# A change to a kernel

A Trainium2 kernel in raw Bass. Each change is traced through the code before it is run; then its result is given, and at the end why.

## The inputs

From the reference program:

~~~python
kernel_name = 'mk_gnn_resnorm_d4_gnn_r8_589de8'
~~~

The reference program's inputs, by name, type and shape:

~~~text
x: float32 [6250, 128]
src: int32 [206250]
dst: int32 [206250]
edge_weight: float32 [206250]
edge_weight1: float32 [206250, 1]
L0_gnn_query_kernel: float32 [128, 128]
L0_gnn_query_bias: float32 [128]
L0_gnn_key_kernel: float32 [128, 128]
L0_gnn_key_bias: float32 [128]
L0_gnn_kernel: float32 [128, 128]
L0_gnn_bias: float32 [128]
L1_gnn_theta_w: float32 [128, 128]
L1_gnn_phi_w: float32 [128, 128]
L1_gnn_fc1_w: float32 [128, 128]
L1_gnn_bn0_g: float32 [128]
L1_gnn_bn0_b: float32 [128]
L1_gnn_bn1_g: float32 [128]
L1_gnn_bn1_b: float32 [128]
L2_gnn_W: float32 [128, 128]
L2_gnn_b: float32 [128]
L2_gnn_gamma: float32 [128]
L2_gnn_beta: float32 [128]
L3_gnn_W1: float32 [128, 128]
L3_gnn_b1: float32 [128]
L3_gnn_W2: float32 [128, 128]
L3_gnn_b2: float32 [128]
~~~

## The kernel

This version passes the check below. Parts that the changes do not touch are left out, as marked.

~~~python
from contextlib import ExitStack
import concourse.bass as bass
from concourse import mybir
F32 = mybir.dt.float32
BF16 = mybir.dt.bfloat16
I32 = mybir.dt.int32
I16 = mybir.dt.int16
U32 = mybir.dt.uint32
U8 = mybir.dt.uint8
ALU = mybir.AluOpType
ACT = mybir.ActivationFunctionType
AX = mybir.AxisListType.X
P = 128
# ... lines 14 to 16 left out
G = 4
GE = G * P
# ... lines 19 to 26 left out
        self.NB1 = (self.NB + 2) // 2 * 2
# ... lines 28 to 43 left out
        self.eng, self.sem, self.n = eng, sem, 0
# ... lines 45 to 65 left out
    def sb(name, cols, dt=F32, parts=P):
        return ctx.enter_context(nc.sbuf_tensor(name, [parts, cols], dt))
    def ps(name, cols, dt=F32):
        return ctx.enter_context(nc.psum_tensor(name, [P, cols], dt))
    def sem(name, own=False):
        if own:
            return k["sems"].ctx.enter_context(nc.semaphore(name))
        taken.append(k["sems"].take(name))
        return taken[-1]
    ctx.push(lambda et, ev, tb: None if et else (k["sems"].hand_back(taken) if taken else None))
    return sb, ps, sem
def phase_constants(nc, s, x_in, k):
    with ExitStack() as ctx:
        sb, ps, sem = scope(nc, ctx, k)
# ... lines 80 to 84 left out
        with nc.Block() as block:
# ... lines 86 to 92 left out
            def _(dve):
# ... lines 94 to 99 left out
                c.go(nc.vector.tensor_copy(k["iota_2"][:, :], f2[:, :]))
# ... lines 101 to 109 left out
                c.go(nc.vector.tensor_scalar(k["before"][:, 3 * P:], ff[:, :], col, None, ALU.is_lt))
                c.step(nc.vector.tensor_scalar(k["after"][:, :], ff[:, :], col, None, ALU.is_gt))
# ... lines 112 to 123 left out
def phase_sort_input(nc, s, z, k, a, key_in, other_in, weight_in, tag):
    with ExitStack() as ctx:
        sb, ps, sem = scope(nc, ctx, k)
# ... lines 127 to 159 left out
        with nc.Block() as block:
# ... lines 161 to 188 left out
            def _(dve):
# ... lines 190 to 235 left out
                if not z.LT:
                    dve.wait_ge(nxt_in, 16)
                    c.step(nc.vector.tensor_tensor(nxt[:, :], nxt[:, :], kf[:, :], ALU.is_lt))
                    nc.vector.tensor_reduce(bad[:, :], nxt[:, :], AX, ALU.add).then_inc(bad_made, 1)
# ... lines 240 to 259 left out
def one_hot(nc, k, out, n, values, t0):
    return nc.vector.tensor_tensor(out[:, :].rearrange("p (v t) -> p v t", t=8),
                                   k["iota_8"][:, 0:8 * n].rearrange("p (v t) -> p v t", t=8),
                                   values[:, bass.ds(t0, 8)].unsqueeze(1).broadcast_to([P, n, 8]), ALU.is_equal)
def of_tile(t, j):
    return t[:, :].rearrange("p (v t) -> p v t", t=8)[:, :, j]
class Histogram:
    def __init__(self, nc, s, k, a, sb, ps, sem, tag):
# ... lines 268 to 271 left out
        self.made = [sem(f"onehot_made{u}") for u in range(2)]
# ... lines 273 to 277 left out
    def vector_half(self, dve, i, u):
# ... lines 279 to 281 left out
        one_hot(self.nc, self.k, self.hi1[u], self.s.NB1, self.a["hi"], t0).then_inc(self.made[u], 1)
# ... lines 283 to 289 left out
    def tensor_half(self, pe, i, u):
        pe.wait_ge(self.made[u], i)
# ... lines 292 to 297 left out
def phase_block_counts(nc, s, z, k, a, tag):
    NB1, W = s.NB1, 16 * s.NB1
    with ExitStack() as ctx:
        sb, ps, sem = scope(nc, ctx, k)
        R = range(2)
# ... lines 303 to 305 left out
        made, used = [sem(f"bc_made{u}") for u in R], [sem(f"bc_used{u}") for u in R]
        ready, done, out = sem("bc_ready"), sem("bc_done"), sem("bc_out")
        n = z.TT // 16
        iota = k["iota_8"][:, 0:8 * NB1].rearrange("p (v t) -> p v t", t=8).unsqueeze(1).broadcast_to([P, 2, NB1, 8])
        def hot(u, t0):
            return nc.vector.tensor_tensor(hi1[u][:, :].rearrange("p (m v t) -> p m v t", m=2, t=8), iota,
                                           a["hi"][:, bass.ds(t0, 16)].rearrange("p (m t) -> p m t", t=8).unsqueeze(2)
                                           .broadcast_to([P, 2, NB1, 8]), ALU.is_equal).then_inc(made[u], 1)
# ... lines 314 to 317 left out
        with nc.Block() as block:
            @block.vector
            def _(dve):
# ... lines 321 to 325 left out
                with dve.Fori(0, n // 2) as i:
                    for u in R:
                        dve.wait_ge(used[u], i + 1)
                        hot(u, (i * 2 + u) * 16)
                for u in range(n % 2):
                    dve.wait_ge(used[u], n // 2 + 1)
                    hot(u, (n - 1) * 16)
                dve.wait_ge(done, 1)
                nc.vector.tensor_reduce(a["in_block"][:, :], tot[:, :].rearrange("p (b t) -> p b t", t=8), AX, ALU.add).then_inc(out, 1)
# ... lines 335 to 337 left out
            def _(pe):
                pe.wait_ge(ready, 2)
                nc.tensor.matmul(tot[:, :], zero_b[:, 0:P], zero_b[:, :], start=True, stop=False)
                with pe.Fori(0, n // 2) as i:
                    for u in R:
                        pe.wait_ge(made[u], i + 1)
                        add(u)
                for u in range(n % 2):
                    pe.wait_ge(made[u], n // 2 + 1)
# ... lines 347 to 374 left out
def phase_offsets(nc, s, z, k, a, L, tag):
    with ExitStack() as ctx:
        sb, ps, sem = scope(nc, ctx, k)
        NB1 = s.NB1
# ... lines 379 to 390 left out
        with nc.Block() as block:
# ... lines 392 to 402 left out
                nc.tensor.matmul(p1[:, NB1:2 * NB1], k["after"][:, :], a["counts"][:, :], start=True, stop=True).then_inc(sums, 1)
# ... lines 404 to 409 left out
            def _(dve):
# ... lines 411 to 431 left out
                if not z.LT:
# ... lines 433 to 445 left out
                    for n, (b0, b1) in enumerate(block_shares(s)):
                        c.step(nc.vector.tensor_reduce(m[:, n:n + 1], run[:, b0:b1], AX, ALU.add))
# ... lines 448 to 450 left out
                for q in range(z.GC):
                    c.step(nc.vector.tensor_scalar(m[:, 0:s.NB], gend[:, 0:s.NB], gid[:, q:q + 1], None, ALU.is_le))
                    c.step(nc.vector.tensor_reduce(gb[:, q:q + 1], m[:, 0:s.NB], AX, ALU.add))
# ... lines 454 to 459 left out
def phase_positions(nc, s, z, k, a, tag, counted=None):
    with ExitStack() as ctx:
        sb, ps, sem = scope(nc, ctx, k)
        tally = Histogram(nc, s, k, counted, sb, ps, sem, tag + "c") if counted else None
        NB1 = s.NB1
# ... lines 465 to 470 left out
        sel, base = [sb(f"sel{h}" + tag, 4 * NB1) for h in range(2)], [sb(f"base{h}" + tag, 4) for h in range(2)]
# ... lines 472 to 479 left out
        S = {n: [sem(f"{n}{h}") for h in lots] for n in ("krow_in", "oh_turned", "oh_copied", "looked", "counted", "summed", "pos_ready", "ranked")}
        made = [sem(f"q_made{u}") for u in range(2)]
# ... lines 482 to 488 left out
        with nc.Block() as block:
            @block.sync
            def _(sp):
                with if_needed(sp), sp.Fori(1, n + 2) as i:
                    for h in lots:
                        sp.wait_ge(S["ranked"][h], i)
# ... lines 495 to 497 left out
            def _(dve):
                def build(i, u):
                    t0 = (i - 1) * 16 + u * 8
                    for h in (2 * u, 2 * u + 1):
                        dve.wait_ge(S["looked"][h], i)
                    one_hot(nc, k, lo1[u], P, a["lo"], t0)
                    one_hot(nc, k, hi1[u], NB1, a["hi"], t0).then_inc(made[u], 1)
                    for h in (2 * u, 2 * u + 1):
                        dve.wait_ge(S["krow_in"][h], i * 16)
                        for j in range(4):
                            t = t0 + (h % 2) * 4 + j
                            last = nc.vector.scalar_tensor_tensor(
                                out=same[h][:, j * 4 * P:(j * 4 + j + 1) * P], in0=krow[h][:, 0:(j + 1) * P],
                                scalar=a["key"][:, bass.ds(t, 1)], in1=k["before"][:, (3 - j) * P:],
                                op0=ALU.is_equal, op1=ALU.mult, accum_out=rank[h][:, j:j + 1])
                        last.then_inc(S["ranked"][h], 1)
                def select(i, h):
# ... lines 515 to 519 left out
                    nc.vector.tensor_tensor(sel[v][:, :].rearrange("p (j b) -> p j b", j=4), look[v][:, :].rearrange("p (j b) -> p j b", j=4),
                                            hi1[h // 2][:, :].rearrange("p (b t) -> p t b", t=8)[:, v * 4:v * 4 + 4, :], ALU.mult
                                            ).then_inc(S["summed"][h], 1)
                def total(i, h):
                    v = h % 2
                    dve.wait_ge(S["summed"][h], i * 3 - 2)
                    nc.vector.tensor_reduce(base[v][:, :], sel[v][:, :].rearrange("p (j b) -> p j b", j=4), AX, ALU.add
                                            ).then_inc(S["summed"][h], 1)
                def add_rank(i, h):
                    v = h % 2
                    dve.wait_ge(S["summed"][h], i * 3 - 1)
                    dve.wait_ge(S["ranked"][h], i + 1)
# ... lines 532 to 538 left out
                with if_needed(dve):
                    for h in lots:
                        dve.sem_inc(S["ranked"][h], 1)
# ... lines 542 to 544 left out
                    build(1, 0)
                    build(1, 1)
                    if counted:
                        tally.vector_start(dve)
                    with dve.Fori(1, n + 1) as i:
                        for u in range(2):
# ... lines 551 to 554 left out
                            total(i, h0)
                            select(i, h1)
                            add_rank(i, h0)
                            total(i, h1)
# ... lines 559 to 561 left out
                            build(i + 1, u)
# ... lines 563 to 582 left out
            def _(pe):
                with if_needed(pe):
                    if counted:
                        tally.tensor_start()
                    with pe.Fori(1, n + 1) as i:
                        for h in lots:
                            u, v = h // 2, h % 2
                            pe.wait_ge(made[u], i)
# ... lines 591 to 620 left out
def phase_lists(nc, s, z, k, a, L, tag):
    with ExitStack() as ctx:
        sb, ps, sem = scope(nc, ctx, k)
# ... lines 624 to 629 left out
        with nc.Block() as block:
# ... lines 631 to 673 left out
            def _(dve):
# ... lines 675 to 678 left out
                c.step(nc.vector.tensor_tensor(pgj(L["place"]), r4[:, :, :, 0], base[:, :].unsqueeze(2).broadcast_to([P, z.NGS, G]),
# ... lines 680 to 695 left out
    def sb(name, cols, dt=F32, parts=P):
        return ctx.enter_context(nc.sbuf_tensor(name + tag, [parts, cols], dt))
# ... lines 698 to 707 left out
def pair_hot(nc, out, iota, n, values, pairs):
    return nc.vector.tensor_tensor(out.rearrange("p (q v t) -> p q v t", q=pairs, t=2),
                                   iota[:, 0:2 * n].rearrange("p (v t) -> p v t", t=2).unsqueeze(1).broadcast_to([P, pairs, n, 2]),
                                   values.rearrange("p (q t) -> p q t", t=2).unsqueeze(2).broadcast_to([P, pairs, n, 2]), ALU.is_equal)
def of_pair(out, n, j):
    return out.rearrange("p (q v t) -> p q v t", v=n, t=2)[:, j // 2, :, j % 2]
# ... lines 714 to 723 left out
        def sb(name, cols, dt=F32, parts=P):
            return ctx.enter_context(nc.sbuf_tensor(name, [parts, cols], dt))
# ... lines 726 to 751 left out
    return ((rounds_of(eng, L, z) + 1) >> 1).with_bounds(min_val=1, max_val=z.NGS // (2 * U))
def phase_bucket_ranks(nc, s, z, k, a, L, B, T):
    C = z.NGS * G
    NB1, FQ, R = s.NB1, FIELDS, 4
    with ExitStack() as ctx:
        sb, ps, sem = scope(nc, ctx, k)
        si, hi_i, lo_i = sb("bk_si", C, I32), sb("bk_hi", C, I32), sb("bk_lo", C, I32)
        sh, pre, eq = sb("bk_sh", C + 32, BF16), sb("bk_pre", C), sb("bk_eq", C)
# ... lines 760 to 775 stand in the diff
        def gq(t, q):
            return t[:, 0:C].rearrange("p (g q t) -> p g q t", q=2, t=2)[:, :, q, :]
        with nc.Block() as block:
            @block.vector
            def _(dve):
                c = Chain(dve, step)
                n = double_rounds(dve, L, z)
                c.step(nc.vector.tensor_copy(si[:, :], L["gather"][:, 0:C]))
                c.go(nc.vector.tensor_single_scalar(hi_i[:, :], si[:, :], 7, ALU.arith_shift_right))
                c.step(nc.vector.tensor_single_scalar(lo_i[:, :], si[:, :], P - 1, ALU.bitwise_and))
                c.go(nc.vector.tensor_copy(sh[:, 0:C], hi_i[:, :]))
                c.go(nc.vector.memset(sh[:, C:], 0.0))
                c.go(nc.vector.memset(same[:, 0:1], 0.0))
                c.go(nc.vector.tensor_tensor(same[:, 1:], a["gblock"][:, 1:], a["gblock"][:, 0:z.NGS - 1], ALU.is_equal))
                c.go(nc.vector.tensor_copy(after_b[:, :], k["after"][:, :]))
                c.go(nc.vector.tensor_copy(ones_b[:, :], k["ones"][:, :]))
                c.go(nc.vector.memset(crow[0][:, :], 0.0))
# ... lines 793 to 800 stand in the diff
                    dve.wait_ge(counted[u % 2], 4 * i + u // 2 * 2 + 2)
                    for g in range(2):
                        if g == 0:
                            prev = ro[(u - 1) % R][:, 3 * NB1:4 * NB1]
                        else:
                            prev = ro[u][:, NB1:2 * NB1]
                            dve.wait_ge(folded[u], 2 * i + 1)
                        nc.vector.scalar_tensor_tensor(
                            out=ro[u][:, g * 2 * NB1:(g + 1) * 2 * NB1].rearrange("p (c b) -> p c b", c=2),
# ... lines 810 to 828 stand in the diff
                    c.step(nc.vector.tensor_tensor(gj(eq)[:, :, d:], gj(sh)[:, :, d:], gj(sh)[:, :, 0:G - d], ALU.is_equal))
                    c.step(nc.vector.tensor_tensor(gj(pre)[:, :, d:], gj(pre)[:, :, d:], gj(eq)[:, :, d:], ALU.add))
                for q in range(2):
                    c.go(nc.vector.tensor_scalar(f5[:, :, q, 0, :], gq(lo_i, q), 1.0, None, ALU.add))
                    c.go(nc.vector.tensor_scalar(f5[:, :, q, 1, :], gq(L["place"], q), 1.0, None, ALU.add))
                    c.step(nc.vector.tensor_copy(f5[:, :, q, 2, :], gq(L["weight"], q)))
                    c.step(nc.vector.tensor_tensor(gq(rest, q), gq(L["weight"], q), f5[:, :, q, 2, :], ALU.subtract))
                    c.step(nc.vector.tensor_copy(f5[:, :, q, 3, :], gq(rest, q)))
# ... lines 837 to 854 stand in the diff
                c.step(nc.vector.tensor_single_scalar(lo_i[:, :], si[:, :], P - 1, ALU.bitwise_and))
                c.go(nc.vector.tensor_copy(T["slot"][:, 0:C], lo_i[:, :]))
                c.go(nc.vector.tensor_copy(rest[:, :], hi_i[:, :]))
                dve.wait_ge(step, c.n)
                c.step(nc.vector.scalar_tensor_tensor(out=T["key"][:, 0:C], in0=rest[:, :], scalar=64.0, in1=sh[:, 0:C],
                                                      op0=ALU.mult, op1=ALU.add))
            @block.tensor
            def _(pe):
# ... lines 863 to 875 stand in the diff
                eng.sem_inc(counted[e], 8)
                eng.wait_ge(cleared, 2)
                with eng.Fori(1, n + 1) as i:
                    for u in range(e, R, 2):
                        bs = [eng.value_load(L["block"][0:1, bass.ds((i - 1) * 8 + u * 2 + g, 1)], min_val=0, max_val=s.NB) for g in range(2)]
                        eng.wait_ge(folded[u], 2 * i + 2)
                        for g in range(2):
                            eng.wait_ge(counted[e], 4 * i + 4 + u // 2 * 2 + g)
                            eng.sem_inc(count_go[e], 1)
                            copy(crow[e][:, bass.ds(bs[g] * NB1, NB1)], ro[u][0:1, (2 * g + 1) * NB1:(2 * g + 2) * NB1]).then_inc(counted[e], 1)
# ... lines 886 to 897 left out
def phase_bucket_tables(nc, s, z, k, a, L, B, T, kept):
    NB1, OV, XC = s.NB1, B.OV, B.XC
    F = 1 + OV
    with ExitStack() as ctx:
        sb, ps, sem = scope(nc, ctx, k)
# ... lines 903 to 919 left out
        def by_db(t):
            return t[:, :].unsqueeze(1).broadcast_to([P, XC, NB1])
        def x3(t):
            return t[:, :].rearrange("p (c b) -> p c b", b=NB1)
        with nc.Block() as block:
# ... lines 925 to 929 left out
            def _(dve):
# ... lines 931 to 939 left out
                c.step(nc.vector.tensor_reduce(q1[:, :], ov[:, :], AX, ALU.max))
                c.step(nc.vector.tensor_scalar(keep[:, :], few[:, :], -1.0, 1.0, ALU.mult, ALU.add))
                c.step(nc.vector.tensor_tensor(vals[:, 0:1], q1[:, :], keep[:, :], ALU.mult))
                for q in range(OV):
                    v = vals[:, 1 + q:2 + q]
                    c.step(nc.vector.tensor_scalar(m[:, :], inc[:, :], float(q), None, ALU.is_le))
                    c.step(nc.vector.tensor_reduce(blk[:, q:q + 1], m[:, :], AX, ALU.add))
                    c.step(nc.vector.tensor_tensor(m[:, :], m[:, :], inc[:, :], ALU.mult))
                    c.step(nc.vector.tensor_reduce(q1[:, :], m[:, :], AX, ALU.max))
# ... lines 949 to 953 left out
                ident = k["ident"][0:NB1, 0:NB1].unsqueeze(2)
                d3 = dg[:, :].rearrange("p (b f) -> p b f", f=F + OV)
                c.step(nc.vector.tensor_tensor(d3[:, :, 0:F], ident.broadcast_to([NB1, NB1, F]),
                                               vals[:, :].unsqueeze(1).broadcast_to([NB1, NB1, F]), ALU.mult))
                nc.vector.tensor_tensor(d3[:, :, F:], ident.broadcast_to([NB1, NB1, OV]),
                                        blk[:, :].unsqueeze(1).broadcast_to([NB1, NB1, OV]), ALU.mult).then_inc(dg_made, 1)
# ... lines 960 to 992 left out
                by_x = idx[:, :].unsqueeze(2).broadcast_to([P, XC, NB1])
# ... lines 994 to 1002 left out
                for t, v in zip(got, (k["iota_f"], xst, L["gcount"], adj, spans)):
                    c.step(nc.vector.tensor_tensor(x3(e2), x3(e1), v[:, 0:NB1].unsqueeze(1).broadcast_to([P, XC, NB1]), ALU.mult))
                    c.step(nc.vector.tensor_reduce(t[:, :], x3(e2), AX, ALU.add))
# ... lines 1006 to 1039 left out
def phase_bucket_fill(nc, s, z, k, L, B, T):
    NT, OV, FQ = B.AT, B.OV, FIELDS
    with ExitStack() as ctx:
        sb, ps, sem = scope(nc, ctx, k)
# ... lines 1044 to 1062 left out
        with nc.Block() as block:
            @block.vector
            def _(dve):
# ... lines 1066 to 1070 left out
                with dve.Fori(0, nw) as w:
# ... lines 1072 to 1077 left out
                    with dve.Fori(g0, g1) as g:
# ... lines 1079 to 1082 left out
                        nc.vector.tensor_tensor(here.rearrange("p (q v t) -> p q v t", q=2, t=2),
                                                cur[:, :].unsqueeze(1).unsqueeze(3).broadcast_to([P, 2, NT, 2]),
                                                T["key"][:, bass.ds(g * G, G)].rearrange("p (q t) -> p q t", t=2).unsqueeze(2)
                                                .broadcast_to([P, 2, NT, 2]), ALU.is_equal).then_inc(tile_made, 1)
                        pair_hot(nc, put[:, bass.ds(half * (G * P), G * P)], k["iota_2"], P, T["slot"][:, bass.ds(g * G, G)], 2)
                        dve.wait_ge(tile_made, c + 1)
                        nc.vector.tensor_tensor(spread_[:, bass.ds(half * SP_, SP_)].rearrange("p (x v t) -> p x v t", v=NT, t=2),
                                                here.rearrange("p (q y) -> p q y", q=2).unsqueeze(2).broadcast_to([P, 2, FQ, NT * 2]),
                                                T["fields"][:, bass.ds(g * FQ * G, FQ * G)].rearrange("p (x t) -> p x t", t=2)
                                                .unsqueeze(2).broadcast_to([P, 2 * FQ, NT, 2]), ALU.mult).then_inc(spread_made, 1)
            @block.tensor
            def _(pe):
# ... lines 1095 to 1097 left out
                with pe.Fori(0, nw) as w:
# ... lines 1099 to 1101 left out
                    with pe.Fori(g0, g1) as g:
# ... lines 1103 to 1105 left out
                        for t in range(G):
                            last = nc.tensor.matmul(
                                acc[:, :], of_pair(put[:, bass.ds(half * (G * P), G * P)], P, t),
                                of_pair(spread_[:, bass.ds(half * SP_, SP_)], FQ * NT, t), start=False, stop=False)
# ... lines 1110 to 1166 left out
def pair_one_hot(nc, k, out, lst, at, pairs):
    return nc.vector.tensor_tensor(
        out[:, :].rearrange("p (e q v t) -> p e q v t", e=2, q=2, t=2)[:, :, 0:pairs],
        k["iota1_2"][:, :].rearrange("p (v t) -> p v t", t=2).unsqueeze(1).unsqueeze(1).broadcast_to([P, 2, pairs, P, 2]),
        lst[:, bass.ds(at, 8)].rearrange("p (e q t) -> p e q t", e=2, t=2)[:, :, 0:pairs].unsqueeze(3).broadcast_to([P, 2, pairs, P, 2]),
        ALU.is_equal)
def phase_spmm(nc, s, k, B, table, width, acc, weighted, tag):
    NQ, AT, OV, FG = B.NQ, B.AT, B.OV, FIELDS * G
    R = Ring(NQ, 4)
    with ExitStack() as ctx:
        sb, ps, sem = scope(nc, ctx, k)
        lst = sb("sp_lst" + tag, 2 * B.cols, BF16)
        oh = [sb(f"sp_oh{r}" + tag, 8 * P, BF16) for r in range(R.size)]
        ohw = [sb(f"sp_ohw{r}" + tag, 3 * G * P, BF16) for r in range(R.size)] if weighted else None
        adj = [sb(f"sp_adj{r}" + tag, G * P, F32 if weighted else BF16) for r in range(R.size)]
        over, total = sb("sp_over" + tag, OV * width, F32 if weighted else BF16), sb("sp_total" + tag, width)
# ... lines 1183 to 1190 left out
        with nc.Block() as block:
# ... lines 1192 to 1195 left out
            def _(dve):
# ... lines 1197 to 1199 left out
                with dve.Fori(0, nw) as w:
                    at = (w & 1) * B.cols
                    dve.wait_ge(lists_ready, w + 1)
                    def pair(q):
                        r = R.slot(q)
                        dve.wait_ge(adj_made[r], R.before(w, q) + 1)
                        pair_one_hot(nc, k, oh[r], lst, at + q * FG, B.held(q) // 2).then_inc(paired[r] if weighted else oh_made[r], 1)
                    def weigh(q):
# ... lines 1208 to 1210 left out
                        return nc.vector.tensor_tensor(
                            ohw[r][:, 0:n * 6 * P].rearrange("p (x v t) -> p x v t", v=P, t=2),
                            oh[r][:, G * P:(G + 2 * n) * P].rearrange("p (q y) -> p q y", q=n).unsqueeze(2).broadcast_to([P, n, 3, 2 * P]),
                            lst[:, bass.ds(at + q * FG + 8, 6 * n)].rearrange("p (x t) -> p x t", t=2).unsqueeze(2).broadcast_to([P, 3 * n, P, 2]),
# ... lines 1215 to 1224 left out
            def _(pe):
# ... lines 1226 to 1229 left out
                with pe.Fori(0, nw) as w:
                    for q in range(NQ + 1):
                        if q < NQ:
# ... lines 1233 to 1235 left out
                            for t in range(B.held(q)):
                                part = aps[r][:, t * P:(t + 1) * P]
                                at_src = of_pair(oh[r][:, :], P, t)
# ... lines 1239 to 1242 left out
                                else:
                                    last = nc.tensor.matmul(part, at_src, of_pair(oh[r][:, :], P, G + t), start=True, stop=True)
# ... lines 1245 to 1260 left out
            def _(act):
# ... lines 1262 to 1264 left out
                with act.Fori(0, nw) as w:
# ... lines 1266 to 1273 left out
                    nc.scalar.copy(total[:, :], out[:, :]).then_inc(gathered, 1)
            @block.gpsimd
            def _(pool):
# ... lines 1277 to 1286 left out
                with pool.Fori(0, nw) as w:
# ... lines 1288 to 1292 left out
                    for c in range(width // D):
                        nc.gpsimd.tensor_tensor(acc[:, bass.ds(b * D, D)], acc[:, bass.ds(b * D, D)], total[:, c * D:(c + 1) * D], ALU.add
# ... lines 1295 to 1300 left out
def load_piece(B, eng, w, n, buf, landed, rows=None):
# ... lines 1302 to 1304 left out
    src = rows[bass.ds(w, 1), :] if not isinstance(w, int) else rows[w:w + 1, :]
# ... lines 1306 to 1313 left out
def phase_bucket_sort(nc, s, k, B):
    NT, AT, NQ, FQ, RC = B.NT, B.AT, B.NQ, FIELDS, B.raw_cols
    R, LAG, AHEAD = Ring(NQ, 3, True), 2, 3
    p0 = 2
    assert R.uses[R.slot(NQ - 1)] == 1
    with ExitStack() as ctx:
        sb, ps, sem = scope(nc, ctx, k)
# ... lines 1321 to 1325 left out
        oh = [sb(f"bs_oh{r}", GE, BF16) for r in range(R.size)]
# ... lines 1327 to 1337 left out
        l_made, ranked, rk_set, oh_made, placed = ([sem(f"bs_{x}{r}") for r in range(R.size)] for x in
                                                           ("l_made", "ranked", "rk_set", "oh_made", "placed"))
        last_q = NQ - 1
        fields = sps[:, :].rearrange("p (q j f) -> p f q j", j=G, f=FQ)
        with nc.Block() as block:
# ... lines 1343 to 1377 left out
            def _(pe):
                nw = B.windows(pe, s)
                for r in range(R.size):
                    pe.sem_inc(l_made[r], 1)
                    pe.sem_inc(ranked[r], 1)
# ... lines 1383 to 1387 left out
                def rank(w, q):
# ... lines 1389 to 1393 left out
                    last.then_inc(ranked[r], 1)
                for q in range(AHEAD):
                    rank(0, q)
                with pe.Fori(0, nw) as w:
                    half = (w & 1) * RC
                    pe.wait_ge(raw_in, w * 16 + 16)
                    for q in range(NQ):
# ... lines 1401 to 1405 left out
                        for j in range(B.held(q)):
                            t = q * G + j
                            last = nc.tensor.matmul(sps[:, t * FQ:(t + 1) * FQ], of_pair(oh[r][:, :], P, j), at[:, t, :], start=True, stop=True)
# ... lines 1409 to 1418 left out
            def _(act):
                nw = B.windows(act, s)
                def keep_rank(w, q):
                    r = R.slot(q)
                    act.wait_ge(ranked[r], R.before(w, q) + 2)
# ... lines 1424 to 1450 left out
            def _(dve):
# ... lines 1452 to 1465 left out
                def own_keys(w):
                    half, at = (w & 1) * RC, (w & 1) * KW
                    dve.wait_ge(raw_in, w * 16 + 16)
                    nc.vector.tensor_scalar(key[:, bass.ds(at, KW)].rearrange("p (t d) -> p t d", d=2),
                                            lin[:, bass.ds(half, AT)].unsqueeze(2).broadcast_to([P, AT, 2]),
# ... lines 1471 to 1473 left out
                def compare(w, q):
                    r, n = R.slot(q), B.held(q)
                    dve.wait_ge(ranked[r], R.before(w, q) + 1)
                    nc.vector.tensor_tensor(lt[r][:, 0:n * P].rearrange("p (j e d) -> p j e d", j=n, d=2),
                                            krow[:, bass.ds((w & 1) * (AT * P) + q * GE, n * P)].rearrange("p (j e d) -> p j e d", j=n, d=2),
                                            key[:, bass.ds((w & 1) * KW + q * G * 2, n * 2)].rearrange("p (j d) -> p j d", d=2).unsqueeze(2)
                                            .broadcast_to([P, n, P // 2, 2]), ALU.is_gt).then_inc(l_made[r], 1)
                def hot(w, q):
                    r = R.slot(q)
                    dve.wait_ge(rk_set[r], R.before(w, q) + 2)
                    dve.wait_ge(placed[r], R.before(w, q) + (p0 if q == last_q else 1))
                    pair_hot(nc, oh[r][:, 0:B.held(q) * P], k["iota_2"], P, rk[r][:, 0:B.held(q)], B.held(q) // 2).then_inc(oh_made[r], 1)
                def step_ahead(w, q):
# ... lines 1487 to 1492 left out
                    hot(w, q)
# ... lines 1494 to 1514 left out
        sb, ps, sem = scope(nc, ctx, k)
# ... lines 1516 to 1523 left out
    F, R = weights.shape[1], 3
    with ExitStack() as ctx:
        sb, ps, sem = scope(nc, ctx, k)
# ... lines 1527 to 1571 left out
def phase_parts(nc, s, k, src, rest, parts, pairs=()):
    with ExitStack() as ctx:
        sb, ps, sem = scope(nc, ctx, k)
        step, stored = sem("parts_step"), sem("parts_stored")
        made, less = ([sem(f"parts_{x}{u}") for u in range(2)] for x in ("made", "less"))
        p4 = parts[:, :].rearrange("p (b c f) -> p b c f", c=3, f=D)
        at = [slice(0, s.NB1 // 2), slice(s.NB1 // 2, s.NB1)]
        def cast(copy, u, c):
            return copy(p4[:, at[u], c, :], blocks(rest if c else src)[:, at[u], :]).then_inc(made[u], 1)
        with nc.Block() as block:
# ... lines 1582 to 1586 left out
            def _(dve):
                def lessen(u, c):
                    dve.wait_ge(made[u], c + 1)
# ... lines 1590 to 1598 left out
                for u in range(2):
                    dve.wait_ge(made[u], 3)
# ... lines 1601 to 1613 left out
        sb, ps, sem = scope(nc, ctx, k)
# ... lines 1615 to 1619 left out
def over_blocks(row, s):
    return row.unsqueeze(1).broadcast_to([P, s.NB1, row.shape[1]])
def blocks(t, f=D):
    return t[:, :].rearrange("p (b f) -> p b f", f=f)
def phase_layernorm(nc, s, k, y, tag):
    with ExitStack() as ctx:
        sb, ps, sem = scope(nc, ctx, k)
        sq, m, sd, rs = sb("ln_sq" + tag, s.NB1 * D), sb("ln_m" + tag, s.NB1), sb("ln_sd" + tag, s.NB1), sb("ln_rs" + tag, s.NB1)
        step, centred, squared, var_ready, sd_ready = sem("ln_step"), sem("ln_centred"), sem("ln_squared"), sem("ln_var"), sem("ln_sd")
        with nc.Block() as block:
            @block.vector
            def _(dve):
                c = Chain(dve, step)
                c.step(nc.vector.tensor_reduce(m[:, :], blocks(y), AX, ALU.add))
                c.step(nc.vector.tensor_scalar(m[:, :], m[:, :], 1.0 / D, None, ALU.mult))
                nc.vector.tensor_tensor(blocks(y), blocks(y), m[:, :].unsqueeze(2).broadcast_to([P, s.NB1, D]),
                                        ALU.subtract).then_inc(centred, 1)
                dve.wait_ge(squared, 1)
                c.step(nc.vector.tensor_reduce(m[:, :], blocks(sq), AX, ALU.add))
# ... lines 1639 to 1641 left out
                c.step(nc.vector.tensor_tensor(blocks(k["x"]), blocks(y), rs[:, :].unsqueeze(2).broadcast_to([P, s.NB1, D]), ALU.mult))
# ... lines 1643 to 1651 left out
def phase_self_scores(nc, s, k, qf, kf, own, most):
    with ExitStack() as ctx:
        sb, ps, sem = scope(nc, ctx, k)
# ... lines 1655 to 1657 left out
        with nc.Block() as block:
            @block.vector
            def _(dve):
                c = Chain(dve, step)
                for b in range(0, s.NB1, W):
                    n = min(W, s.NB1 - b)
                    c.step(nc.vector.tensor_tensor(prod[:, 0:n * D], qf[:, b * D:(b + n) * D], kf[:, b * D:(b + n) * D], ALU.mult))
                    c.step(nc.vector.tensor_reduce(own[:, b * H:(b + n) * H], prod[:, 0:n * D].rearrange("p (m d) -> p m d", d=HD), AX, ALU.add))
                c.step(nc.vector.tensor_copy(most[:, :], own[:, :]))
def phase_scores(nc, s, k, B, QP, KP):
    NQ, NT, OV, TW = B.NQ, B.NT, B.OV, 3 * D
# ... lines 1669 to 1672 left out
    with ExitStack() as ctx:
        sb, ps, sem = scope(nc, ctx, k)
# ... lines 1675 to 1693 left out
        with nc.Block() as block:
# ... lines 1695 to 1735 left out
            def _(dve):
# ... lines 1737 to 1768 left out
                with dve.Fori(0, nw) as w:
                    half = (w & 1) * (NT * H)
                    dve.wait_ge(att_stored, w * 32 + 32)
                    for q in range(NQ):
# ... lines 1773 to 1781 left out
                        nc.vector.tensor_reduce(att[:, bass.ds(half, NT * H)].rearrange("p (j q h) -> p q j h", j=G, h=H)[:, q, 0:n],
                                                prod[x][:, 0:n * D].rearrange("p (j h d) -> p j h d", j=n, d=HD), AX, ALU.add).then_inc(summed[x], 1)
# ... lines 1784 to 1830 left out
def phase_maxima(nc, s, k, B, most):
    NQ, NT, OV = B.NQ, B.NT, B.OV
    W, HQ, S = NT * H, NQ * H, s.NB * H
    twos = [range(q, min(q + 2, NQ)) for q in range(0, NQ, 2)]
    last = len(twos) - 1
    R = Ring(len(twos), 3, True)
    r_last = R.slot(last)
    with ExitStack() as ctx:
        sb, ps, sem = scope(nc, ctx, k)
# ... lines 1840 to 1842 left out
        oh = [sb(f"x_oh{r}", 2 * GE, BF16) for r in range(R.size)]
# ... lines 1844 to 1851 left out
        with nc.Block() as block:
            @block.sync
            def _(sp):
# ... lines 1855 to 1860 left out
                def load(n, w):
# ... lines 1862 to 1865 left out
                    sp.dma_start(mask[:, bass.ds(half * GE, GE)],
                                 B.mask[bass.ds(w, 1), :].rearrange("o (q x) -> (o q) x", x=GE).unsqueeze(1).broadcast_to([NQ, H, GE])
# ... lines 1868 to 1881 left out
            def _(pe):
# ... lines 1883 to 1901 left out
                with pe.Fori(0, nw) as w:
# ... lines 1903 to 1905 left out
                    for d, sets in enumerate(twos):
                        r = R.slot(d)
                        pe.wait_ge(oh_made[r], R.before(w, d) + 1)
                        for q in sets:
                            for j in range(B.held(q)):
                                t = q * G + j
                                into = mps[:, t * H:(t + 1) * H] if t < s.NB else eps[:, (t - s.NB) * H:(t - s.NB + 1) * H]
                                for c in range(3):
                                    end = nc.tensor.matmul(into, of_pair(oh[r][:, :], P, t - sets[0] * G),
# ... lines 1915 to 1920 left out
            def _(dve):
# ... lines 1922 to 1945 left out
                def hot(w, d):
                    r, n, at = R.slot(d), sum(B.held(q) for q in twos[d]), twos[d][0] * G
                    if d == 0:
                        dve.wait_ge(ends_in, w * 16 + 16)
                    dve.wait_ge(used[r], R.before(w, d) + 1)
                    values = ends[:, at:at + n] if isinstance(w, int) else ends[:, bass.ds((w & 1) * NT + at, n)]
                    pair_hot(nc, oh[r][:, 0:n * P], k["iota1_2"], P, values, n // 2).then_inc(oh_made[r], 1)
# ... lines 1953 to 2020 left out
        sb, ps, sem = scope(nc, ctx, k)
# ... lines 2022 to 2044 left out
def phase_messages(nc, s, k, B, VP, mparts, acc):
    NQ, NT, OV, TW, M = B.NQ, B.NT, B.OV, 3 * D, D + H
# ... lines 2047 to 2051 left out
    with ExitStack() as ctx:
        sb, ps, sem = scope(nc, ctx, k)
# ... lines 2054 to 2056 left out
        oh, diff, msg, sums = ([sb(f"m_{x}{r}", n) for r in range(X.size)] for x, n in
# ... lines 2058 to 2070 left out
        with nc.Block() as block:
# ... lines 2072 to 2092 left out
            def _(dve):
# ... lines 2094 to 2113 left out
                with dve.Fori(0, B.windows(dve, s)) as w:
# ... lines 2115 to 2125 left out
                    for q in range(NQ):
# ... lines 2127 to 2132 left out
                        nc.vector.tensor_tensor(m4[:, :, 0:D].rearrange("p j (h d) -> p j h d", h=H),
                                                vps[x][:, 0:n * D].rearrange("p (j h d) -> p j h d", j=n, h=H),
                                                m4[:, :, D:].unsqueeze(3).broadcast_to([P, n, H, HD]), ALU.mult).then_inc(msg_made[x], 1)
# ... lines 2136 to 2144 left out
            def _(pe):
# ... lines 2146 to 2149 left out
                with pe.Fori(0, B.windows(pe, s)) as w:
# ... lines 2151 to 2164 left out
                    def values(q):
# ... lines 2166 to 2199 left out
            def _(act):
# ... lines 2201 to 2211 left out
                with act.Fori(0, B.windows(act, s)) as w:
# ... lines 2213 to 2218 left out
                    def cast(q):
# ... lines 2220 to 2222 left out
                        nc.scalar.copy(oh[x][:, 0:B.held(q) * P], ops[:, 0:B.held(q) * P]).then_inc(oh_made[x], 1)
# ... lines 2224 to 2271 left out
        sb, ps, sem = scope(nc, ctx, k)
# ... lines 2273 to 2290 left out
def phase_edge_tiles(nc, s, k, B, PP, RP, e_tiles, stats):
    NQ, NT, OV, TW = B.NQ, B.NT, B.OV, 3 * D
# ... lines 2293 to 2297 left out
        sb, ps, sem = scope(nc, ctx, k)
# ... lines 2299 to 2402 left out
def phase_fc_tiles(nc, s, k, B, fcT, sc, sh, e_tiles, stats, empty):
    NQ = B.NQ
    X, I = Ring(NQ, 4, True), Ring(NQ, 8)
    R = range(X.size)
    a0 = max(X.uses)
    with ExitStack() as ctx:
        sb, ps, sem = scope(nc, ctx, k)
# ... lines 2410 to 2414 left out
        with nc.Block() as block:
# ... lines 2416 to 2428 left out
            def _(act):
                nc.scalar.activation(r0[:, :], sh, ACT.Relu).then_inc(r0_made, 1)
                for u in R:
                    act.sem_inc(z_made[u], 1)
                with act.Fori(0, fast_windows(act, s, B)) as w:
                    for q in range(NQ):
# ... lines 2435 to 2439 left out
                        nc.scalar.activation(act_t[x][:, 0:m], ein[i][:, 0:m], ACT.Relu, bias=sh, scale=sc).then_inc(a_made[x], 1)
# ... lines 2441 to 2464 left out
def phase_out_tiles(nc, s, k, B, fcs, shrow, sc, sh, e_tiles, acc, counts):
    NQ, NT, FG = B.NQ, B.NT, FIELDS * G
    D1 = D + 1
    X = Ring(NQ, 4, True)
    R = range(X.size)
    last_q = NQ - 1
    with ExitStack() as ctx:
        sb, ps, sem = scope(nc, ctx, k)
        ein, act_t, zs, oh = ([sb(f"u_{x}{u}", GE) for u in R] for x in ("e", "a", "z", "oh"))
# ... lines 2474 to 2481 left out
        with nc.Block() as block:
# ... lines 2483 to 2502 left out
            def _(act):
# ... lines 2504 to 2506 left out
                def normalise(w, q):
# ... lines 2508 to 2511 left out
                    nc.scalar.activation(act_t[x][:, 0:m], ein[x][:, 0:m], ACT.Relu, bias=sh, scale=sc).then_inc(a_made[x], 1)
# ... lines 2513 to 2590 left out
def phase_edge_sums(nc, s, z, k, L, PP, table, e_dram, stats, kept):
    with ExitStack() as ctx:
        sb, ps, sem = scope(nc, ctx, k)
        R = range(U)
        row = [sb(f"e_row{u}", G * D) for u in R]
        oh = [sb(f"e_oh{u}", G * P, BF16) for u in R]
# ... lines 2597 to 2602 left out
        S = {n: [sem(f"e_{n}{u}") for u in R] for n in
             ("idx_set", "oh_made", "oh_turned", "oh_copied", "e_made", "e_copied", "e_free", "stored", "stat")}
# ... lines 2605 to 2689 left out
        sb, ps, sem = scope(nc, ctx, k)
# ... lines 2691 to 2729 left out
def phase_fc_stats(nc, s, z, k, L, fcT, sc, sh, e_dram, stats):
    with ExitStack() as ctx:
        sb, ps, sem = scope(nc, ctx, k)
        R = range(U)
# ... lines 2734 to 2736 left out
        S = {n: [sem(f"f_{n}{u}") for u in R] for n in ("e_in", "a_made", "z_made", "stat")}
        with nc.Block() as block:
# ... lines 2739 to 2748 left out
            def _(act):
# ... lines 2750 to 2752 left out
                with act.Fori(1, n + 1) as i:
                    for u in R:
                        act.wait_ge(S["e_in"][u], i * 16)
                        act.wait_ge(S["z_made"][u], i)
                        nc.scalar.activation(act_t[u][:, :], ein[u][:, :], ACT.Relu, bias=sh, scale=sc).then_inc(S["a_made"][u], 1)
# ... lines 2758 to 2774 left out
def phase_fc_weights(nc, s, k, fc, sc, sh, fcs, shrow):
    with ExitStack() as ctx:
        sb, ps, sem = scope(nc, ctx, k)
        t, dg = sb("w_t", D), sb("w_dg", D)
        p1, p2 = ps("w_p1", D), ps("w_p2", D)
        step, made, done = sem("w_step"), sem("w_made"), sem("w_done")
        with nc.Block() as block:
            @block.vector
            def _(dve):
                c = Chain(dve, step)
                nc.vector.tensor_scalar(t[:, :], fc[:, :], sc, None, ALU.mult).then_inc(made, 1)
                nc.vector.tensor_scalar(dg[:, :], k["ident"][:, :], sh, None, ALU.mult).then_inc(made, 1)
# ... lines 2787 to 2792 left out
            def _(pe):
                pe.wait_ge(made, 2)
                nc.tensor.transpose(p1[:, :], t[:, :], k["ident"][:, :]).then_inc(done, 1)
                nc.tensor.matmul(p2[:, :], k["ones"][:, :], dg[:, :], start=True, stop=True).then_inc(done, 1)
def phase_edge_out(nc, s, z, k, L, fcs, shrow, sc, sh, e_dram, acc, counts, kept):
    D1 = D + 1
    with ExitStack() as ctx:
        sb, ps, sem = scope(nc, ctx, k)
        R = range(U)
# ... lines 2802 to 2805 left out
        oh = [sb(f"o_oh{u}", G * P) for u in R]
# ... lines 2807 to 2809 left out
        S = {n: [sem(f"o_{n}{u}") for u in R] for n in ("e_in", "a_made", "z_made", "z_shifted", "z_relu", "oh_made", "summed", "copied")}
        chain, add_go, loaded = sem("o_chain"), sem("o_add_go"), sem("o_loaded")
        place = sb("o_place", z.NGS * G)
        with nc.Block() as block:
# ... lines 2814 to 2824 left out
            def _(act):
# ... lines 2826 to 2828 left out
                def normalise(i):
                    for u in R:
                        act.wait_ge(S["e_in"][u], i * 16)
                        act.wait_ge(S["z_made"][u], i)
                        nc.scalar.activation(act_t[u][:, :], ein[u][:, :], ACT.Relu, bias=sh, scale=sc).then_inc(S["a_made"][u], 1)
# ... lines 2834 to 2911 left out
        sb, ps, sem = scope(nc, ctx, k)
# ... lines 2913 to 2927 left out
        sb, ps, sem = scope(nc, ctx, k)
# ... lines 2929 to 2944 left out
        sb, ps, sem = scope(nc, ctx, k)
# ... lines 2946 to 2997 left out
        sb, ps, sem = scope(nc, ctx, k)
# ... lines 2999 to 3004 left out
def phase_turn(nc, k, pairs, tag):
    with ExitStack() as ctx:
        sb, ps, sem = scope(nc, ctx, k)
        tp = ps("t_tp" + tag, len(pairs) * P)
        diff = [sb(f"t_diff{n}" + tag, P) for n in range(len(pairs))]
        made, turned, out = sem("t_made"), sem("t_turned"), sem("t_out")
        with nc.Block() as block:
            @block.vector
            def _(dve):
                for n, (dst, src, minus) in enumerate(pairs):
                    if minus is None:
                        nc.vector.tensor_copy(diff[n][:, :], src[:, :]).then_inc(made, 1)
                    else:
                        nc.vector.tensor_tensor(diff[n][:, :], src[:, :], minus[:, :], ALU.subtract).then_inc(made, 1)
# ... lines 3019 to 3023 left out
            def _(pe):
                pe.wait_ge(made, len(pairs))
# ... lines 3026 to 3028 left out
def gnn_kernel(nc, x, src, dst, edge_weight, q_w, q_b, k_w, k_b, v_w, att_bias, theta, phi, fc1, g0, b0, g1, b1,
# ... lines 3030 to 3039 left out
    with ExitStack() as top:
# ... lines 3041 to 3058 left out
        L.update(slow=tile(top, "slow_rounds", 1, I32, 1), paths=tile(top, "paths", 2))
        kept = (dram("kept_place", [P, zd.NGS * G]), nc.dram_tensor("kept_gather", [P, (zd.NGS + U) * G], U32).ap())
        with ExitStack() as c0:
            C = zd.NGS * G
# ... lines 3063 to 3151 left out
        sb, ps, sem = scope(nc, ctx, k)
# ... lines 3153 to 3160 left out
        sb, ps, sem = scope(nc, ctx, k)
# ... lines 3162 to 3193 left out
~~~

## The check

Each version is built for the chip and then run in the instruction-level simulator with its race detector on. The run must end, and the outputs must be finite and agree with the reference within bounds. A version can fail by a data race, a semaphore race, a deadlock, NaN or inf, wrong values, a read of memory that it has not written, or a refusal by the build. The simulator fills memory that was never written with NaN and refuses most reads of bytes that still belong to an earlier tile.

## Change 1, to the kernel above

~~~diff
--- before.py
+++ after.py
@@ -760,16 +760,20 @@
         rr, rest = sb("bk_rr", C), sb("bk_rest", C)
         same = sb("bk_same", z.NGS)
         after_b, ones_b = sb("bk_after", P, BF16), sb("bk_ones", P, BF16)
-        oh = [sb(f"bk_oh{u}", 8 * NB1, BF16) for u in range(R)]
-        ro = [sb(f"bk_ro{u}", 4 * NB1) for u in range(R)]
-        sel = [sb(f"bk_sel{u}", 8 * NB1) for u in range(2)]
+        V = R // 2
+        oh2 = [sb(f"bk_oh{v}", 16 * NB1, BF16) for v in range(V)]
+        ro2 = [sb(f"bk_ro{v}", 8 * NB1) for v in range(V)]
+        oh = [oh2[u // 2][:, u % 2 * 8 * NB1:(u % 2 + 1) * 8 * NB1] for u in range(R)]
+        ro = [ro2[u // 2][:, u % 2 * 4 * NB1:(u % 2 + 1) * 4 * NB1] for u in range(R)]
+        sel = [sb(f"bk_sel{v}", 16 * NB1) for v in range(V)]
         crow = [sb(f"bk_crow{e}", NB1 * NB1, F32, 1) for e in range(2)]
         rt = [ps(f"bk_rt{u}", 4 * NB1) for u in range(R)]
         step, cleared, cnt_in = sem("bk_step"), sem("bk_cleared"), sem("bk_cnt_in")
-        made, ranked, folded = ([sem(f"bk_{n}{u}") for u in range(R)] for n in ("made", "ranked", "folded"))
+        made = [sem(f"bk_made{v}") for v in range(V)]
+        ranked, folded = ([sem(f"bk_{n}{u}") for u in range(R)] for n in ("ranked", "folded"))
         counted, count_go = [sem(f"bk_counted{e}") for e in range(2)], [sem(f"bk_count_go{e}") for e in range(2)]
         merged = sem("bk_merged")
-        chosen = [sem(f"bk_chosen{u}") for u in range(2)]
+        chosen = [sem(f"bk_chosen{v}") for v in range(V)]
         f5 = T["fields"][:, :].rearrange("p (g q f t) -> p g q f t", q=2, f=FQ, t=2)
         def gj(t):
             return t[:, 0:C].rearrange("p (g j) -> p g j", j=G)
@@ -793,8 +797,6 @@
                 c.go(nc.vector.memset(crow[1][:, :], 0.0))
                 c.step(nc.vector.memset(ro[R - 1][:, :], 0.0))
                 dve.sem_inc(cleared, 2)
-                def build(i, u):
-                    pair_hot(nc, oh[u % R][:, :], k["iota_2"], NB1, sh[:, bass.ds((i - 1) * 16 + u * 8, 8)], 4).then_inc(made[u % R], 1)
                 def fold(i, u):
                     g0 = (i - 1) * 8 + u * 2
                     dve.wait_ge(ranked[u], i)
@@ -810,19 +812,24 @@
                             in0=prev.unsqueeze(1).broadcast_to([P, 2, NB1]), scalar=same[:, bass.ds(g0 + g, 1)],
                             in1=rt[u][:, g * 2 * NB1:(g + 1) * 2 * NB1].rearrange("p (c b) -> p c b", c=2),
                             op0=ALU.mult, op1=ALU.add).then_inc(folded[u], 1)
-                def choose(i, u):
-                    dve.wait_ge(folded[u], 2 * i + 2)
+                def choose(i, v):
+                    for u in (2 * v, 2 * v + 1):
+                        dve.wait_ge(folded[u], 2 * i + 2)
                     nc.vector.tensor_tensor(
-                        sel[u % 2][:, :].rearrange("p (g t b) -> p g t b", g=2, t=G),
-                        ro[u][:, :].rearrange("p (g c b) -> p g c b", g=2, c=2)[:, :, 0, :].unsqueeze(2).broadcast_to([P, 2, G, NB1]),
-                        oh[u][:, :].rearrange("p (q b t) -> p q t b", q=4, t=2), ALU.mult).then_inc(chosen[u % 2], 1)
-                def total(i, u):
-                    dve.wait_ge(chosen[u % 2], 4 * i - 3 + 2 * (u // 2))
-                    nc.vector.tensor_reduce(rr[:, bass.ds((i - 1) * 32 + u * 8, 8)], sel[u % 2][:, :].rearrange("p (t b) -> p t b", b=NB1),
-                                            AX, ALU.add).then_inc(chosen[u % 2], 1)
+                        sel[v][:, :].rearrange("p (g t b) -> p g t b", g=4, t=G),
+                        ro2[v][:, :].rearrange("p (g c b) -> p g c b", g=4, c=2)[:, :, 0, :].unsqueeze(2).broadcast_to([P, 4, G, NB1]),
+                        oh2[v][:, :].rearrange("p (q b t) -> p q t b", q=8, t=2), ALU.mult).then_inc(chosen[v], 1)
+                def total(i, v):
+                    dve.wait_ge(chosen[v], 2 * i - 1)
+                    nc.vector.tensor_reduce(rr[:, bass.ds((i - 1) * 32 + v * 16, 16)], sel[v][:, :].rearrange("p (t b) -> p t b", b=NB1),
+                                            AX, ALU.add).then_inc(chosen[v], 1)
+                def hot(i, v):
+                    values = sh[:, v * 16:v * 16 + 16] if isinstance(i, int) else sh[:, bass.ds((i - 1) * 32 + v * 16, 16)]
+                    pair_hot(nc, oh2[v][:, :], k["iota_2"], NB1, values, 8).then_inc(made[v], 1)
                 for u in range(R):
                     dve.sem_inc(folded[u], 2)
-                    pair_hot(nc, oh[u][:, :], k["iota_2"], NB1, sh[:, u * 8:u * 8 + 8], 4).then_inc(made[u], 1)
+                for v in range(V):
+                    hot(1, v)
                 c.go(nc.vector.memset(rr[:, :], 0.0))
                 c.go(nc.vector.memset(pre[:, :], 0.0))
                 for d in range(1, G):
@@ -837,18 +844,21 @@
                     c.step(nc.vector.tensor_tensor(gq(rest, q), gq(rest, q), f5[:, :, q, 3, :], ALU.subtract))
                     c.step(nc.vector.tensor_copy(f5[:, :, q, 4, :], gq(rest, q)))
                 with dve.Fori(1, n + 1) as i:
-                    for u in range(R):
-                        fold(i, u)
-                        if u > 0:
-                            total(i, u - 1)
-                            pair_hot(nc, oh[u - 1][:, :], k["iota_2"], NB1, sh[:, bass.ds(i * 32 + (u - 1) * 8, 8)], 4).then_inc(made[u - 1], 1)
-                        choose(i, u)
-                    total(i, R - 1)
-                    pair_hot(nc, oh[R - 1][:, :], k["iota_2"], NB1, sh[:, bass.ds(i * 32 + (R - 1) * 8, 8)], 4).then_inc(made[R - 1], 1)
+                    for v in range(V):
+                        fold(i, 2 * v)
+                        if v:
+                            total(i, v - 1)
+                        dve.wait_ge(folded[2 * v], 2 * i + 2)
+                        fold(i, 2 * v + 1)
+                        if v:
+                            hot(i + 1, v - 1)
+                        choose(i, v)
+                    total(i, V - 1)
+                    hot(i + 1, V - 1)
                 for e in range(2):
                     dve.wait_ge(counted[e], 4 * n + 8)
                 nc.vector.tensor_tensor(crow[0][:, :], crow[0][:, :], crow[1][:, :], ALU.max).then_inc(merged, 1)
-                dve.wait_ge(chosen[1], n * 4)
+                dve.wait_ge(chosen[V - 1], n * 2)
                 c.step(nc.vector.tensor_tensor(rr[:, :], rr[:, :], pre[:, :], ALU.add))
                 c.step(nc.vector.tensor_copy(si[:, :], rr[:, :]))
                 c.go(nc.vector.tensor_single_scalar(hi_i[:, :], si[:, :], 7, ALU.arith_shift_right))
@@ -863,13 +873,14 @@
                 n = double_rounds(pe, L, z)
                 with pe.Fori(1, n + 1) as i:
                     for u in range(R):
-                        pe.wait_ge(made[u], i)
+                        if u % 2 == 0:
+                            pe.wait_ge(made[u // 2], i)
                         pe.wait_ge(folded[u], 2 * i)
                         for g in range(2):
                             for c, w in enumerate((after_b, ones_b)):
                                 for j in range(G):
                                     last = nc.tensor.matmul(rt[u][:, (2 * g + c) * NB1:(2 * g + c + 1) * NB1], w[:, :],
-                                                            of_pair(oh[u][:, :], NB1, g * G + j), start=(j == 0), stop=(j == G - 1))
+                                                            of_pair(oh[u], NB1, g * G + j), start=(j == 0), stop=(j == G - 1))
                         last.then_inc(ranked[u], 1)
             def keep_counts(eng, copy, e):
                 n = double_rounds(eng, L, z)
~~~

### Trace

1. The diff, in order.
 - Allocation: `oh` (4 tiles of 8·NB1 BF16) becomes views of `oh2` (2 tiles of 16·NB1). `ro` becomes views of `ro2` (2 tiles of 8·NB1). `sel` doubles in width. `made` and `chosen` become one semaphore per pair v, with V = 2.
 - `build` is removed.
 - `choose` and `total` work on pairs, and `hot` is new.
 - Prologue: `hot(1, v)` replaces four `pair_hot` calls.
 - Main loop: reordered, with an added `dve.wait_ge(folded[2 * v], 2 * i + 2)`.
 - Tail: the wait is now `chosen[V - 1]` at `n * 2`.
 - PE: `made[u // 2]` is waited only for even u, and `of_pair(oh[u], ...)` takes an AP.

2. Views. `oh[1] = oh2[0][:, 8*NB1:16*NB1]`, `oh[2] = oh2[1][:, 0:8*NB1]`, and `ro[3] = ro2[1][:, 4*NB1:8*NB1]`. Precedence makes `u % 2 * 8 * NB1` equal to (u%2)·8·NB1, which is right. Later uses such as `ro[u][0:1, ...]`, `ro[R - 1][:, :]` and `ro[u][:, ...].rearrange` slice an AP again; the file already slices APs returned by `gj` and `gq`. `of_pair` calls `out.rearrange` directly, so passing `oh[u]` without `[:, :]` is fine. No column lies outside a tile.

3. Layout of `hot`. `pair_hot(..., values, 8)` writes (q v t) with q=8, v=NB1, t=2: 16·NB1 columns, the whole of `oh2[v]`. Tile u owns four pairs of 2·NB1, which is 8·NB1, exactly its view. `values` holds 16 entries: tile 2v's eight, then tile 2v+1's eight. For v=1 the prologue reads `sh[:, 16:32]`, as the removed u=2 and u=3 calls did together. In the loop, `hot(i + 1, v)` gives offset i·32+16v, the same words as before.

4. Does the last `hot` run past `sh`? At i=n, v=1 it reads n·32+16 to n·32+32. The removed call at u=3 also ended at n·32+32. With n at most NGS//(2U) and eight groups of four columns used per trip, n·32 fits in C. The pad is 32 columns, cleared by `memset(sh[:, C:], 0.0)`. That closes the bound and the written state.

5. Shapes in `choose`. The output is [4, 4, NB1]. In0 is `ro2[v]` as (g=4, c=2, b), taking c=0 and broadcasting over t. Since `ro[2v]` holds g 0..1 and `ro[2v+1]` holds g 2..3 in the same (g c b) order, g=4 spans the joined tile. In1 is [8, 2, NB1]; flattened, q·2+t = g·4+j, so elements match. The old form paired [2, 4, NB1] with [4, 2, NB1] in the same manner, so grouping differed there too with equal element counts. All operands are SBUF starting at partition 0, so the Trainium skill's warning about different start quadrants on VectorE does not apply. Free dimensions remain three per operand.

6. `total`. It reduces (t=16, b=NB1) into `rr` at (i-1)·32+16v, width 16. For i=1 this covers 0..15 and 16..31; for i=n it ends at n·32 ≤ C. Coverage is unchanged.

7. RAW between folds. `fold(i,1)` g=0 reads `ro[0][:, 3*NB1:4*NB1]`, written by `fold(i,0)` g=1. Formerly `choose(i,0)` held the wait in between. Is the dependency now naked? The added `dve.wait_ge(folded[2 * v], 2 * i + 2)` stands between: `folded[0]` starts at 2, reaches 3 and 4 at i=1, and the wait asks for 4. `fold(i,2)` reads `ro[1]`; `choose(i,0)` waits on both `folded[0]` and `folded[1]`. `fold(i+1,0)` reads `ro[3]`; `choose(i,1)` waited `folded[3]`. At i=1 `ro[3]` was cleared under `c.step`. Each crossing has a wait.

8. One trip in full, i=1:
 - v=0: fold 0, wait `folded[0]`≥4, fold 1, choose 0 (`chosen[0]`=1).
 - v=1: fold 2, total 0 (needs `chosen[0]`≥1, sets 2), wait `folded[2]`≥4, fold 3, hot(2,0), choose 1, total 1, hot(2,1).
 At i=2 choose makes `chosen[0]` 3 and total waits 2·2-1=3. The last total leaves 2n. All increments come from VectorE, whose queue the Trainium skill gives as strict FIFO.

9. Overwrite of `oh2[0]` by `hot(i+1,0)`. The readers are PE at trip i for u=0 and 1, and `choose(i,0)`. Both folds waited `ranked[0]` and `ranked[1]` ≥ i, each incremented by the last matmul of its group; the skill states matmuls complete in program order. `total(i,0)` waited for choose. For `oh2[1]`, `ranked[2]`, `ranked[3]` and `total(i,1)` do the same.

10. PE's removed odd wait. At u=1 PE has passed `made[0]`≥i, and that increment follows the instruction writing both halves. u=3 is covered by `made[1]`. `made` cannot confuse trips: hot(i+1) follows `ranked` of trip i, and that follows PE's wait. `choose` reading `oh2` needs `hot` complete: `ranked[2v]` ≥ i was reached only after PE saw `made[v]`.

11. WAR on `ro` and `sel`. `fold(i+1,0)` writes `ro2[0]`, read by `choose(i,0)`; `total(i,0)` waited for that choose. ScalarE or another engine's copies of `ro[u]` are guarded by `counted[u % 2]` ≥ 4i+2(u//2)+2: at i=1, 6 and 8 against an initial 8; at i=2, 10 and 12, met after that tile's two copies of trip 1. `sel[v]` is rewritten by `choose(i+1,v)` after `total(i,v)`; between them lie folds on the same FIFO engine and waits on their `folded`, so total is finished.

12. PSUM. `rt` is unchanged. PE writes `rt[u]` at trip i only after `folded[u]` ≥ 2i, that is, after both folds of trip i-1 on it. No new bank user appears.

13. Deadlock. DVE at `fold(i,0)` needs `ranked[0]`≥i, needing `made[0]`=i from `hot(i,0)` in the previous trip and `folded[0]`=2i. `fold(i,2)` needs `made[1]`=i, issued at the end of the previous trip. Copies need `folded[u]`≥2i+2, and later folds need only the previous trip's copies. The `count_go` increments in `keep_counts` are unaltered. No cycle forms.

14. Tail. `chosen[1]`≥2n covers `total(n,1)`; `total(n,0)` came earlier and precedes `fold(n,3)`, already waited. So the `rr` add reads finished data. `crow` and `merged` are untouched. SBUF grows only by `sel`, 64·NB1 bytes per partition; the space total cannot be formed, and two semaphores are saved.

15. Weighing: no fault was found. The riskiest new access is `fold(i, 2v+1)` reading the just-written `ro[2v]` after `choose` moved away, closed by `dve.wait_ge(folded[2 * v], 2 * i + 2)`. The forecast is a pass, with residual doubt over space and unprinted lines.

Verdict before the run: it passes the check (chance of passing: 91 in 100).

### Result

The version passed the check. It also gave the right result on a Trainium2 chip.

## Why change 1 passed

A near version failed with a data race:

~~~text
RaceCondition: Single-core race (core 0)
READ(bk_ro0) without proper synchronization with prior op WRITE(bk_ro0) which is DVE instruction #257, but this READ is only synchronized with DVE instructions through #256.
[cut]
~~~

From that version to this one:

~~~diff
--- before.py
+++ after.py
@@ -847,7 +847,9 @@
                     for v in range(V):
                         fold(i, 2 * v)
+                        if v:
+                            total(i, v - 1)
+                        dve.wait_ge(folded[2 * v], 2 * i + 2)
                         fold(i, 2 * v + 1)
                         if v:
-                            total(i, v - 1)
                             hot(i + 1, v - 1)
                         choose(i, v)
~~~

The riskiest spot is `fold(i, 2 * v + 1)`. Its `g == 0` part takes `prev = ro[(u - 1) % R][:, 3 * NB1:4 * NB1]`, which the `g == 1` part of `fold(i, 2 * v)` has just written. Before the change `choose(i, u)` stood between the two folds and opened with `dve.wait_ge(folded[u], 2 * i + 2)`. Now `choose` runs once per pair, after both folds, so that wait comes too late. The added `dve.wait_ge(folded[2 * v], 2 * i + 2)` replaces it: `folded[0]` starts at 2, each fold adds 2, and at i = 1 the wait asks for 4.

The near version lacks this line. Its message reports a read of `bk_ro0` ordered only through DVE #256, while the write is DVE #257. The message does not say which calls these are; likely the write is `g == 1` of `fold(i, 0)` and the read is `g == 0` of `fold(i, 1)`. The near version also places `total` later, but `total` touches `sel` and `rr`, not `ro`.

The rule comes from the Trainium skill's VectorE page: the DRAIN does not make a same-engine read-after-write safe. The message agrees. The passing version also ran right on the chip; no chip run of the near version is shown.

The trace in hindsight. The forecast was right. Step 7 decided it: it asked whether the dependency was bare once `choose` moved and closed it with the line whose absence raced. One detail in step 2 is not borne out: the printed lines slice what `gj` returns, but `gq` slices inside itself and its result is passed whole. The conclusion about the views stands. The recount agrees: `counted` 6, 8, 10 and 12 against a start of 8, `chosen` ending at 2n, and `sel` growing by 64·NB1 bytes.

Steps 4 and 6 rest on `U`, whose value is not printed, for n·32 ≤ C; the removed calls reached the same end, n·32+32. The pass settles, for the checked inputs, step 14's doubt over space and the doubt over unprinted lines.

To carry over. When per-tile VectorE steps are merged into per-pair steps, check whether the moved step carried the only semaphore wait between one instruction's write and the next one's read. Queue order on VectorE does not replace that wait.
